# A change to a kernel

A Trainium2 kernel in raw Bass. Each change is traced through the code before it is run; then its result is given, and at the end why.

## The inputs

From the reference program:

~~~python
kernel_name = 'mk_gnn_resnorm_d2_gnn_r32_d7b6f4'
~~~

The reference program's inputs, by name, type and shape:

~~~text
x: float32 [3125, 64]
src: int32 [100000]
dst: int32 [100000]
edge_attr_16: float32 [100000, 16]
L0_gnn_W_att: float32 [64, 16]
L0_gnn_W_i: float32 [64, 64]
L0_gnn_b_i: float32 [64]
L0_gnn_W_j: float32 [64, 64]
L0_gnn_b_j: float32 [64]
L0_gnn_W_v: float32 [64, 64]
L0_gnn_b_v: float32 [64]
L0_gnn_res_dense_W: float32 [3, 64, 64]
L0_gnn_res_dense_b: float32 [3, 64]
L0_gnn_res_res_W: float32 [3, 64, 64]
L0_gnn_res_res_b: float32 [3, 64]
L0_gnn_gate: float32 [64]
L1_gnn_l1_wq: float32 [64, 128]
L1_gnn_l1_bq: float32 [128]
L1_gnn_l1_wk: float32 [64, 128]
L1_gnn_l1_bk: float32 [128]
L1_gnn_l1_wv: float32 [64, 128]
L1_gnn_l1_bv: float32 [128]
L1_gnn_l1_ws: float32 [64, 64]
L1_gnn_l1_bs: float32 [64]
L1_gnn_l2_wq: float32 [64, 128]
L1_gnn_l2_bq: float32 [128]
L1_gnn_l2_wk: float32 [64, 128]
L1_gnn_l2_bk: float32 [128]
L1_gnn_l2_wv: float32 [64, 128]
L1_gnn_l2_bv: float32 [128]
L1_gnn_l2_ws: float32 [64, 64]
L1_gnn_l2_bs: float32 [64]
~~~

## The kernel

This version passes the check below. Parts that the changes do not touch are left out, as marked.

~~~python
from contextlib import ExitStack
import concourse.bass as bass
from concourse import mybir
N = 3125
E = 100000
F = 64
R = 16
P = 125
NT = N // P
G = 8
EP = 128
EJ = -(-E // (EP * 2 * G)) * 2 * G
NG = EJ // G
SHORT = E // EP
LONGS = E - EP * SHORT
TAILG = SHORT // G
assert SHORT + 1 <= EJ and TAILG == NG - 1 and LONGS % 16 == 0
HALF = (NT + 1) // 2
HC = HALF * P
LC = HC // 5
CH = 7
LOADS = 2 * 7 + 2
BLK = 4
MW = 112
D = BLK * MW
ND = CH * D
ON = ND // MW
QN = 5
QUINTS = NT // QN
SLOTS = 28
CBUFS = 3
LEAD = 3
PART = 16
PP = PART + LEAD
LAST = 2 * CH - 1
JOIN = CH
JLEAD = -8
JPP = 21
JPART = 5
EARLY = 17
INVERT = 11
BANKS = 6
EMPTY = 2.0 ** -60
STEEP = 6e28
assert SLOTS == NT + LEAD and EARLY + 4 == JPP == NT - 4 and NT + JLEAD == EARLY
assert ND >= N and D <= 512 and MW <= P
FILLS = 50
EARLY_FILLS = 8
FILL = -(-(N * ND + 2 * EP) // (128 * FILLS))
HI = 5
LO = N // HI
LOW = LO + 7
PIECES = 3
BEHIND = 4
KC = N // 2
KEY0 = KC * (ND + 1)
EARLIER = 4 * EP
SPLIT = P // 16 * 16
BIG = 1e30
FLOOR = -1e20
HEADS = 2
EXP_LN_SET = 6
ATT = CH * NT
def build(nc, x, src, dst, edge_attr, W_att, W_i, b_i, W_j, b_j, W_v, b_v, rd_W, rd_b, rr_W, rr_b, gate,
          wq1, bq1, wk1, bk1, wv1, bv1, ws1, bs1, wq2, bq2, wk2, bk2, wv2, bv2, ws2, bs2, out):
    f32 = mybir.dt.float32
    f16 = mybir.dt.float16
    bf16 = mybir.dt.bfloat16
    i32 = mybir.dt.int32
    ALU = mybir.AluOpType
    ACT = mybir.ActivationFunctionType
    AX = mybir.AxisListType.X
    layers = [(wq1, bq1, wk1, bk1, wv1, bv1, ws1, bs1), (wq2, bq2, wk2, bk2, wv2, bv2, ws2, bs2)]
    xj_dram = nc.dram_tensor("xj_rows", [N, F], f32, kind="Internal").ap()
    cnt_dram = nc.dram_tensor("edge_counts", [128 * FILLS * FILL, 1], f32, kind="Internal").ap()
# ... lines 76 to 78 left out
    with ctx:
        ctx.enter_context(nc.allow_non_contiguous_dma(reason="short bias columns"))
        def sb(name, cols, dt=f32):
            return ctx.enter_context(nc.sbuf_tensor(name, [128, cols], dt))
        sems = {}
        def sem(name):
            if name not in sems:
                sems[name] = ctx.enter_context(nc.semaphore(name))
            return sems[name]
        T = sb("scores", SLOTS * HEADS * D)
        XH = sb("nodes_and_gaps", QN * D + ON * F)
# ... lines 90 to 97 left out
        CL = sb("counts_and_logs", CBUFS * QN * D)
        WL = sb("layer_weights", 128 + 128 + 128 + 64)
        BR = sb("bias_rows", 2 * 128 + 64)
        BC = sb("bias_columns", 19)
# ... lines 102 to 107 left out
        PS = ctx.enter_context(nc.psum_tensor("PS", [128, 8, 512], f32))
        def grid(t, a, off=0, b=None, parts=128):
            return t[0:parts, off:off + a * b].rearrange("p (a b) -> p a b", b=b)
        X = CL[0:P, 2000:2000 + (NT + 1) * F].rearrange("p (j h f) -> p j h f", h=2, f=F)
        X1 = X1t[0:P, 0:NT * F].rearrange("p (t f) -> p t f", f=F)
        H = Ht[0:P, 0:NT * F].rearrange("p (t f) -> p t f", f=F)
        BD = grid(SKt, 9, 0, 128)
        BDraw = grid(T, 9, 0, 128)
        xT2 = CL[:, 4600:4600 + HC]
        M = kTt[:, 0:HC]
        Z = qTt[:, 0:HC]
        LG = Vt[:, 0:HC]
        XA = hTt[:, 0:HC]
        XJ = T[:, 1200:1200 + HC]
# ... lines 122 to 124 left out
        def take(n):
            at[0] += n
            return at[0] - n
        def taken(n):
            o = take(n)
            return T[:, o:o + n]
        def taken16(n, dt):
            return taken((n + 1) // 2).bitcast(dt)
# ... lines 133 to 160 left out
        def col(n):
            sc[0] += n
            assert sc[0] <= 192
            return small[:, sc[0] - n:sc[0]]
# ... lines 165 to 174 left out
        AGG = X
        Ts = T[0:P, :].rearrange("p (s h d) -> p s h d", s=SLOTS, h=HEADS)
        RM, MB = (t[0:P, :].rearrange("p (h d) -> p h d", h=HEADS) for t in (Rt, MBt))
        RP = PS[0:P, 6:8, 0:D]
        C5 = [CL[0:P, r * QN * D:(r + 1) * QN * D].rearrange("p (t d) -> p t d", t=QN) for r in range(CBUFS)]
        qT, kT = qTt[:, :], kTt[:, :]
        V = Vt[0:P, :].rearrange("p (t h c) -> p t h c", t=NT, h=HEADS)
# ... lines 182 to 186 left out
        ones = SKt[0:P, o + 192:o + 224]
        O = Ht[0:MW, :].rearrange("p (t f) -> p t f", t=ON)
# ... lines 189 to 192 left out
        def rows_of(l):
            return slice(F * l, F * l + F)
        def wq_(l):
            return WL[rows_of(l), 0:128]
        def wk_(l):
            return WL[rows_of(l), 128:256]
        def wv_(l):
            return WL[rows_of(l), 256:384]
        def ws_(l):
            return WL[rows_of(l), 384:448]
        skip_and_ws = WL[:, 384:448]
        def h_(l, a, n):
            return hTt[rows_of(l), a:a + n]
        def by_vector(g, i):
            return g == LAST and i % QN in (1, 3, 4)
# ... lines 208 to 221 left out
        def pause_of(g):
            return JPP if g == JOIN else PP
        def slot_of(g, i):
            return (i + (i >= pause_of(g))) % 2
        def projects(g):
            return g - 2 if g >= 2 and g not in (JOIN, JOIN + 1) else None
        AO, DEN = PS[:, 4, 0:D], PS[:, 5, 0:D]
        lin5 = PS[:, 0:5, 0:LC]
        def qk_bank(n):
            return PS[:, n % BANKS, 0:D]
        def product(stage, a):
            return PS[:, (5 * stage + a) % 8, 0:LC]
        def cols(v, a):
            return v[:, a * LC:(a + 1) * LC]
        def five(v):
            return v.rearrange("p (a b) -> p a b", a=5)
        def edge_parts(a):
            cut = LONGS * (SHORT + 1)
            return [(slice(0, LONGS), SHORT + 1, a[0:cut]), (slice(LONGS, EP), SHORT, a[cut:E])]
        def load_features(eng, g, u):
            for q, width, rows in edge_parts(edge_attr):
                v = rows.rearrange("(p j) r -> p (j r)", p=q.stop - q.start)
                n = G * R
                if isinstance(g, int) and g == TAILG:
                    n = (width - g * G) * R
                eng.dma_start(f8[u][q, 0:n], v[:, bass.ds(g * (G * R), n)]).then_inc(sem(f"f_loaded{u}"), 16)
        def load_weights(eng, h):
            eng.wait_ge(sem("bd_zeroed"), 1)
            q = slice(64 * h, 64 * h + 64)
            for i, w in enumerate((W_i, W_j, W_v)):
                eng.dma_start(BDraw[q, i, q], w).then_inc(sem("weights_loaded"), 16)
            for i, w in ((3, rd_W), (6, rr_W)):
                eng.dma_start(BDraw[q, i:i + 3, q], w.rearrange("k g f -> g k f")).then_inc(sem("weights_loaded"), 16)
            for i, b in enumerate((b_i, b_j, b_v, gate)):
                eng.dma_start(BC[q, i:i + 1], b.rearrange("(f o) -> f o", o=1)).then_inc(sem("weights_loaded"), 16)
            for i, b in ((4, rd_b), (7, rr_b)):
                eng.dma_start(BC[q, i:i + 3], b.rearrange("k f -> f k")).then_inc(sem("weights_loaded"), 16)
        block = ctx.enter_context(nc.Block())
        @block.sync
        def _(sp):
            xv = x.rearrange("(t p) f -> p t f", p=P)
            for q in (slice(0, SPLIT), slice(SPLIT, P)):
                sp.dma_start(X[q, :, 0, :], xv[q, 0:HALF, :]).then_inc(sem("x_loaded"), 16)
                sp.dma_start(X[q, 0:NT - HALF, 1, :], xv[q, HALF:NT, :]).then_inc(sem("x_loaded"), 16)
            load_weights(sp, 0)
            sp.wait_ge(sem("edges_padded"), 2)
            for a, dest in ((src, src_i), (dst, dst_i)):
                for q, width, keys in edge_parts(a):
                    sp.dma_start(dest[q, 0:width], keys.rearrange("(p j) -> p j", p=q.stop - q.start)
                                 ).then_inc(sem("edges_loaded"), 16)
            sp.dma_start(Watt, W_att).then_inc(sem("watt_loaded"), 16)
            for u in range(2):
                load_features(sp, u, u)
            sp.wait_ge(sem("fills_set"), 1)
            for a in range(FILLS):
                if a == EARLY_FILLS:
                    sp.wait_ge(sem("xj_stored"), 32)
                sp.dma_start(cnt_fills[:, a, :], cfill).then_inc(sem("counts_cleared"), 16)
            for l, (wq, bq, wk, bk, wv, bv, ws, bs) in enumerate(layers):
                for w, dest in ((wq, wq_(l)), (wk, wk_(l)), (wv, wv_(l)), (ws, ws_(l))):
                    sp.dma_start(dest, w).then_inc(sem("layer_weights"), 16)
                for b, i in ((bq, 12 + l), (bk, 14 + l)):
                    sp.dma_start(BC[:, i:i + 1], b.rearrange("(f o) -> f o", o=1)).then_inc(sem("layer_weights"), 16)
                sp.dma_start(BR[:, 128 * l:128 * l + 128], bv.rearrange("(o f) -> o f", o=1).to_broadcast([128, 128])).then_inc(sem("layer_weights"), 16)
            sp.dma_start(BC[F:128, 16:17], layers[0][7].rearrange("(f o) -> f o", o=1)).then_inc(sem("layer_weights"), 16)
            sp.dma_start(BR[:, 256:320], layers[1][7].rearrange("(o f) -> o f", o=1).to_broadcast([128, F])).then_inc(sem("layer_weights"), 16)
            sp.wait_ge(sem("count_added"), 16 * EJ)
            def load(k):
                c, g = k // QUINTS % CH, k % QUINTS
                if k == CBUFS - 1:
                    sp.wait_ge(sem("y_ready"), 5)
                if CBUFS <= k < CH * QUINTS + CBUFS:
                    sp.wait_ge(sem("gaps_stored"), 32 * (k - CBUFS + 1))
                if k >= CBUFS:
                    sp.wait_ge(sem("scored"), QN * (k - CBUFS + 1))
                for q in (slice(0, SPLIT), slice(SPLIT, P)):
                    sp.dma_start(C5[k % CBUFS][q], cnt_rows[q, g * QN:(g + 1) * QN, c * D:(c + 1) * D]).then_inc(sem(f"count_loaded{k % CBUFS}"), 16)
            def store(k):
                c, g = k // QUINTS, k % QUINTS
                sp.wait_ge(sem("steepened"), k + 1)
                for q in (slice(0, SPLIT), slice(SPLIT, P)):
                    sp.dma_start(cnt_rows[q, g * QN:(g + 1) * QN, c * D:(c + 1) * D], C5[k % CBUFS][q]).then_inc(sem("gaps_stored"), 16)
            sp.wait_ge(sem("sum_blocks"), 1)
            for k in range(2 * CH * QUINTS):
                load(k)
                if CBUFS - 1 <= k < CH * QUINTS + CBUFS - 1:
                    store(k - CBUFS + 1)
            sp.wait_ge(sem("result_ready"), 1)
            full = N // MW
            sp.dma_start(out[0:full * MW, :].rearrange("(t p) f -> p t f", p=MW), O[:, 0:full, :]).then_inc(sem("stored"), 16)
            sp.dma_start(out[full * MW:N, :], O[0:N - full * MW, full, :]).then_inc(sem("stored"), 16)
            sp.wait_ge(sem("stored"), 32)
        @block.gpsimd
        def _(pool):
            nc.gpsimd.memset(BDraw, 0.0).then_inc(sem("bd_zeroed"), 1)
            nc.gpsimd.iota(src_i[:, SHORT:EJ], pattern=[[0, EJ - SHORT]], base=N, channel_multiplier=0).then_inc(sem("edges_padded"), 1)
            nc.gpsimd.memset(T[:, dst_o + SHORT:dst_o + EJ], 0.0).then_inc(sem("edges_padded"), 1)
            nc.gpsimd.memset(ident[:, :], 0.0).then_inc(sem("ident_zeroed"), 1)
            pool.wait_ge(sem("ident_zeroed"), 1)
            nc.gpsimd.affine_select(out=ident[:, :], in_=ident[:, :], compare_op=ALU.not_equal, fill=1.0, base=0,
                                    pattern=[[-1, 128]], channel_multiplier=1).then_inc(sem("ident_ready"), 1)
            nc.gpsimd.memset(Wblk, 0.0).then_inc(sem("wblk_zeroed"), 1)
            nc.gpsimd.memset(cfill, EMPTY).then_inc(sem("fills_set"), 1)
            nc.gpsimd.iota(iota_i, pattern=[[1, LOW]], base=0, channel_multiplier=0).then_inc(sem("iota_set"), 1)
            nc.gpsimd.memset(low, float(EARLIER)).then_inc(sem("low_set"), 1)
            pool.wait_ge(sem("low_set"), 1)
            nc.gpsimd.affine_select(out=low, in_=low, compare_op=ALU.is_gt, fill=1.0, base=EP,
                                    pattern=[[-1, 3 * EP]], channel_multiplier=1).then_inc(sem("low_ready"), 1)
            nc.gpsimd.iota(trash_i, pattern=[[EP, 2]], base=N * ND, channel_multiplier=1).then_inc(sem("trash_iota"), 1)
            def settled():
                pool.sem_inc(sem("pool_waited"), 1)
            def gather(g, u, s):
                pool.indirect_dma_start(gx[u][:, s * F:(s + 1) * F], None, xj_dram,
                                        bass.IndirectOffsetOnAxis(ap=dcur[u][:, s:s + 1], axis=0)
                                        ).then_inc(sem(f"gathered{u}"), 16)
            def scatter(h, s, index, value):
                if s % 2 == 0:
                    pool.wait_ge(sem("count_added"), 16 * G * h + 16 * s)
                    settled()
                pool.indirect_dma_start(cnt_dram, bass.IndirectOffsetOnAxis(ap=index[:, s:s + 1], axis=0),
                                        value[:, s:s + 1], None, compute_op=ALU.add
                                        ).then_inc(sem("count_added"), 16)
            def group(g, u, scatters):
                pool.wait_ge(sem("targets_staged"), g + 1)
                if scatters:
                    pool.wait_ge(sem("counts_staged"), 2 * (g - BEHIND) + 2)
                settled()
                for s in range(0, G, 2):
                    if scatters:
                        for e in range(2):
                            scatter(g - BEHIND, s + e, cidx[u], cnt[u])
                    for e in range(2):
                        gather(g, u, s + e)
            pool.wait_ge(sem("xj_stored"), 32)
            for g in range(BEHIND):
                group(g, g % 2, False)
            pool.wait_ge(sem("counts_cleared"), 16 * FILLS)
            with pool.Fori(BEHIND // 2, NG // 2) as k:
                for u in range(2):
                    group(2 * k + u, u, True)
            pool.wait_ge(sem("indexed"), 2 * NG)
            for h in range(NG - BEHIND, NG):
                for s in range(G):
                    scatter(h, s, cidx_all[:, h * G:(h + 1) * G], cnt_all[:, h * G:(h + 1) * G])
            def normalize(g):
                pool.wait_ge(sem("sums_out"), 2 * (g + 1))
                pool.wait_ge(sem("sums_inverted"), 2 * (g + 1))
                nc.gpsimd.tensor_tensor(AOn, AOn, DN, ALU.mult).then_inc(sem("normalized"), 1)
            for g in range(2 * CH):
                pool.wait_ge(sem("max_spread"), g + 1)
                for i in range(NT):
                    if not by_vector(g, i):
                        t = Ts[:, (g * NT + i) % SLOTS]
                        nc.gpsimd.tensor_tensor(t, t, MB, ALU.subtract).then_inc(sem("shifted"), 1)
                    if g == JOIN - 1 and i == 2 or projects(g + 1) is not None and i == INVERT + 3:
                        normalize(g - 1)
                if g == JOIN - 1:
                    normalize(g)
            normalize(LAST)
        @block.scalar
        def _(act):
            ssp_n, lin_n = [0], [0]
            def load_exp_ln():
                act.add_instruction(mybir.InstLoadActFuncSet(name=nc.get_next_instruction_name(), engine=mybir.EngineType.Activation, act_func_set_id=EXP_LN_SET, ins=[], outs=[]))
            load_exp_ln()
            load_weights(act, 1)
            def ssp(z):
                k = ssp_n[0]
                ssp_n[0] += 1
                act.wait_ge(sem("ssp_done"), k)
                nc.scalar.activation(LG, z, ACT.Abs).then_inc(sem("ssp_abs"), 1)
                act.wait_ge(sem("ssp_abs"), k + 1)
                nc.scalar.activation(LG, LG, ACT.Exp, scale=-1.0).then_inc(sem("ssp_exp"), 1)
                act.wait_ge(sem("ssp_exp"), k + 1)
                nc.scalar.activation(LG, LG, ACT.Ln, scale=0.5, bias=halfc[:, :]).then_inc(sem("ssp_ln"), 1)
            def lin_bias(b):
                lin_n[0] += 1
                act.wait_ge(sem("lin_done"), lin_n[0])
                act.wait_ge(sem("ssp_done"), ssp_n[0])
                nc.scalar.activation(five(Z), lin5, ACT.Identity, bias=BC[:, b:b + 1]).then_inc(sem("lin_used"), 1)
                act.wait_ge(sem("lin_used"), lin_n[0])
            act.wait_ge(sem("x_blocks"), 1)
            nc.scalar.activation(xT2[:, 0:1500].rearrange("p (a b) -> p a b", a=3), pairs[0], ACT.Copy).then_inc(sem("xT_copied"), 1)
# ... lines 405 to 430 left out
            def copy_fT(g):
                act.wait_ge(sem("fT_in_psum"), g + 1)
                act.wait_ge(sem("g_in_psum"), g)
                nc.scalar.activation(fT, PS[:, 7, 0:EP], ACT.Copy).then_inc(sem("fT_copied"), 1)
            def edge_group(g, last):
                act.wait_ge(sem("messages"), g + 1)
                nc.scalar.activation(pieces[:, 0, :], msg, ACT.Copy).then_inc(sem("piece1"), 1)
                act.wait_ge(sem("left1"), g + 1)
                nc.scalar.activation(pieces[:, 1, :], left, ACT.Copy).then_inc(sem("piece2"), 1)
                if not last:
                    copy_fT(g + 1)
# ... lines 442 to 473 left out
            def ln_act(k, rows, squares, var):
                act.wait_ge(sem("ln_centered"), k + 1)
                nc.scalar.activation(squares, rows, ACT.Square).then_inc(sem("ln_squared"), 1)
                act.wait_ge(sem("ln_var"), k + 1)
                nc.scalar.activation(var, var, ACT.Sqrt).then_inc(sem("ln_std"), 1)
# ... lines 479 to 485 left out
            def logs(k):
                act.wait_ge(sem(f"count_loaded{k % CBUFS}"), 32 * (k // CBUFS + 1))
                nc.scalar.activation(C5[k % CBUFS], C5[k % CBUFS], ACT.Ln, scale=2.0).then_inc(sem("logged"), 1)
            act.wait_ge(sem("sum_bias_set"), 1)
            def copy_q(l, c, bank):
                act.wait_ge(sem("qk_in_psum"), 2 * (CH * l + c) + 2)
                nc.scalar.activation(qT[:, c * D:(c + 1) * D], bank, ACT.Identity, scale=0.125, bias=BC[:, 12 + l:13 + l]
                                     ).then_inc(sem("q_copied"), 1)
            def copy_v(b):
                n = min(4, NT - 4 * b)
                act.wait_ge(sem("v_in_psum"), 7 + b + 1)
                nc.scalar.activation(V[:, 4 * b:4 * b + n].rearrange("p t h c -> p t (h c)"),
                                     PS[0:P, 4 + b % 2, 0:n * 128].rearrange("p (t c) -> p t c", t=n), ACT.Copy).then_inc(sem("v_copied"), 1)
            def spread(g):
                act.wait_ge(sem("max_in_psum"), g + 1)
                nc.scalar.activation(MB, PS[0:P, 6:8, 0:D], ACT.Copy).then_inc(sem("max_spread"), 1)
            def exps(g, i):
                act.wait_ge(sem("shifted_by_vector" if by_vector(g, i) else "shifted"), shifts[g, i])
                t = Ts[:, (g * NT + i) % SLOTS]
                nc.scalar.activation(t, t, ACT.Exp).then_inc(sem("weighed"), 1)
            def copy_sums(g):
                act.wait_ge(sem("weighted_sums"), (g + 1) * NT)
                act.wait_ge(sem("projected"), g)
                nc.scalar.activation(DN, DEN, ACT.Identity, bias=BC[:, 18:19]).then_inc(sem("sums_out"), 1)
                nc.scalar.activation(AOn, AO, ACT.Copy).then_inc(sem("sums_out"), 1)
            def copy_spread(g):
                act.wait_ge(sem("sums_spread"), g + 1)
                nc.scalar.activation(DN, DEN, ACT.Copy).then_inc(sem("spread_copied"), 1)
            def next_h(c):
                act.wait_ge(sem("projected"), c + 1)
                nc.scalar.activation(h_(1, c * D, D), PS[F:128, part_bank, 0:D], ACT.Identity, bias=BC[F:128, 16:17]).then_inc(sem("attended"), 1)
            def begin_max(g):
                act.wait_ge(sem("scored"), g * NT + 1)
                act.wait_ge(sem("max_spread"), g)
                nc.scalar.activation(RP, Ts[:, g * NT % SLOTS], ACT.Copy).then_inc(sem("max_begun"), 1)
            act.wait_ge(sem("bias_scaled"), 1)
            for c in range(CH):
                copy_q(0, c, qk_bank(2 * c + 1))
            for k in range(2):
                logs(k)
            for g in range(2 * CH + 1):
                if g <= LAST and g != JOIN:
                    begin_max(g)
                for i in range(NT):
                    if g:
                        exps(g - 1, i)
                    if g == JOIN:
                        if 1 <= i <= CH - 2:
                            copy_q(1, i - 1, PS[:, 2 * ((i - 1) % 2) + 1, 0:D])
                        if i == JPART + 1:
                            next_h(CH - 2)
                        if i == JPART + 3:
                            copy_q(1, CH - 2, PS[:, 3, 0:D])
                        if i == JPART + 5:
                            begin_max(g)
                    if g < JOIN and projects(g) is not None and i == PART + 2:
                        next_h(projects(g))
                    k = QUINTS * g + i // QN + 2
                    if i % QN == 2 and i < NT - QN and k < CH * QUINTS:
                        logs(k)
                if g == JOIN:
                    copy_sums(g - 1)
                    copy_spread(g - 1)
                    for b in range(5):
                        copy_v(b)
                    next_h(CH - 1)
                    copy_q(1, CH - 1, PS[:, 3, 0:D])
                    for b in (5, 6):
                        copy_v(b)
                    spread(g)
                    continue
                if g:
                    copy_sums(g - 1)
                if g <= LAST:
                    spread(g)
                if g:
                    copy_spread(g - 1)
                k = QUINTS * g + QUINTS + 1
                if k < CH * QUINTS:
                    logs(k)
            ln_act(1, O, osq, ovar)
        @block.vector
        def _(dve):
            ssp_n, lin_n = [0], [0]
            def ssp(z, dest):
                ssp_n[0] += 1
                dve.wait_ge(sem("ssp_ln"), ssp_n[0])
                nc.vector.scalar_tensor_tensor(dest, z, 0.0, LG, ALU.max, ALU.add).then_inc(sem("ssp_done"), 1)
            chain = [0]
            def link(ins):
                chain[0] += 1
                ins.then_inc(sem("vector_chain"), 1)
                dve.wait_ge(sem("vector_chain"), chain[0])
# ... lines 579 to 592 left out
            def prepare_edges():
                dve.wait_ge(sem("edges_loaded"), 64)
                nc.vector.tensor_scalar(srch_all, src_i, float(-KC), None, ALU.add).then_inc(sem("edges_ready"), 1)
                nc.vector.tensor_scalar(dsth_all, dst_i, float(-KC), None, ALU.add).then_inc(sem("edges_ready"), 1)
                nc.vector.tensor_copy(dstf_all, dst_i).then_inc(sem("vector_chain"), 1)
                chain[0] += 1
                link(nc.vector.tensor_copy(srcf_all, src_i))
                nc.vector.scalar_tensor_tensor(key_all, srcf_all, float(ND), dstf_all, ALU.mult, ALU.add).then_inc(sem("vector_chain"), 1)
                chain[0] += 1
                link(nc.vector.tensor_scalar(hi_all, srcf_all, float(LO), None, ALU.is_ge))
                for k in range(2, HI + 1):
                    link(nc.vector.scalar_tensor_tensor(hi_all, srcf_all, float(k * LO), hi_all, ALU.is_ge, ALU.add))
                nc.vector.scalar_tensor_tensor(lo_all, hi_all, float(-LO), srcf_all, ALU.mult, ALU.add).then_inc(sem("edges_ready"), 1)
                for e in range(2):
                    link(nc.vector.tensor_scalar(trash_all[:, e:EJ:2], key_all[:, e:EJ:2], -1.0, trash[:, e:e + 1], ALU.mult, ALU.add))
                nc.vector.tensor_scalar(key_all, key_all, float(-KEY0), None, ALU.add).then_inc(sem("edges_ready"), 1)
                dve.wait_ge(sem("edges_ready"), 4)
            def stage_targets(g, u):
                nc.vector.tensor_copy(dcur[u], dst_i[:, bass.ds(g * G, G)]).then_inc(sem("targets_staged"), 1)
            def stage_counts(h, u, first):
                if not first:
                    dve.wait_ge(sem("count_added"), 16 * G * (h - 1))
                nc.vector.tensor_copy(cidx[u], cidx_all[:, bass.ds(h * G, G)]).then_inc(sem("counts_staged"), 1)
                nc.vector.tensor_copy(cnt[u], cnt_all[:, bass.ds(h * G, G)]).then_inc(sem("counts_staged"), 1)
            def stage_keys(g):
                dve.wait_ge(sem("keys_in_psum"), 2 * g)
                nc.vector.tensor_copy(srch, srch_all[:, bass.ds(g * G, G)]).then_inc(sem("keys_staged"), 1)
                nc.vector.tensor_copy(dsth, dsth_all[:, bass.ds(g * G, G)]).then_inc(sem("keys_staged"), 1)
                nc.vector.tensor_copy(keyc, key_all[:, bass.ds(g * G, G)]).then_inc(sem("key_columns"), 1)
            def dedupe(g):
# ... lines 623 to 634 left out
                dve.wait_ge(sem("moved"), g + 1)
                nc.vector.scalar_tensor_tensor(cidx_all[:, sl], key_all[:, sl], float(KEY0), moved, ALU.add, ALU.add).then_inc(sem("indexed"), 1)
            def match_low(g, s, first):
                if not first:
                    dve.wait_ge(sem("tile_summed"), G * (g - 1) + s + 1)
                nc.vector.tensor_scalar(onehot[:, s, :], iota_h, los[:, s:s + 1], None, ALU.is_equal).then_inc(sem("low_matched"), 1)
# ... lines 641 to 678 left out
            dedupe(0)
            def edge_group(g, u, k, first=False, counts=None, last=False, end=False):
                if not end:
                    stage_keys(g + 1)
                compute(g, u, k, first, counts, last)
                if not end:
                    dedupe(g + 1)
# ... lines 686 to 706 left out
            nc.vector.tensor_tensor(M[:, 0:1500].rearrange("p (a b) -> p a b", a=3), M[:, 0:1500].rearrange("p (a b) -> p a b", a=3),
                                    pairs[0], ALU.add).then_inc(sem("m_part"), 1)
            nc.vector.tensor_tensor(M[:, 1500:HC], M[:, 1500:HC], PS[:, 3, 0:P], ALU.add).then_inc(sem("m_part"), 1)
            dve.wait_ge(sem("m_part"), 2)
            dve.sem_inc(sem("m_updated"), 1)
            for k in range(3):
# ... lines 713 to 716 left out
                for a in range(5):
                    dve.wait_ge(sem("block_ln"), 5 * k + a + 1)
                    nc.vector.scalar_tensor_tensor(cols(XA, a), cols(Z, a), 0.0, cols(LG, a), ALU.max, ALU.add).then_inc(sem("block_ssp"), 1)
                for a in range(5):
                    dve.wait_ge(sem("product_done"), 10 * k + 5 + a + 1)
                    nc.vector.scalar_tensor_tensor(cols(M, a), product(2 * k + 1, a), BC[:, 7 + k:8 + k], cols(M, a), ALU.add, ALU.add
                                                   ).then_inc(sem("residual_added"), 1)
            for a in range(5):
                dve.wait_ge(sem("block_ln"), 15 + a + 1)
                nc.vector.scalar_tensor_tensor(cols(XA, a), cols(M, a), 0.0, cols(LG, a), ALU.max, ALU.add).then_inc(sem("block_ssp"), 1)
            for a in range(5):
                dve.wait_ge(sem("product_done"), 30 + a + 1)
# ... lines 729 to 734 left out
            def layernorm(k, rows, total, squares, var, dest):
                over = list(rows.shape)
                link(nc.vector.tensor_reduce(total, rows, AX, ALU.add))
                link(nc.vector.tensor_scalar(total, total, 1.0 / F, None, ALU.mult))
                nc.vector.tensor_tensor(rows, rows, total.unsqueeze(2).to_broadcast(over), ALU.subtract).then_inc(sem("ln_centered"), 1)
                dve.wait_ge(sem("ln_squared"), k + 1)
                link(nc.vector.tensor_reduce(var, squares, AX, ALU.add))
                nc.vector.tensor_scalar(var, var, 1.0 / F, 1e-5, ALU.mult, ALU.add).then_inc(sem("ln_var"), 1)
                dve.wait_ge(sem("ln_std"), k + 1)
                link(nc.vector.reciprocal(var, var))
                return nc.vector.tensor_tensor(dest, rows, var.unsqueeze(2).to_broadcast(over), ALU.mult)
# ... lines 746 to 753 left out
            for h in range(HEADS):
                q = slice(F * h, F * h + F)
                nc.vector.tensor_scalar(halves[q, :], ident[q, q], 0.5, None, ALU.mult).then_inc(sem("patterns_set"), 1)
            nc.vector.memset(ones, 1.0).then_inc(sem("patterns_set"), 1)
            def copy_k(l, c, bank):
                dve.wait_ge(sem("qk_in_psum"), 2 * (CH * l + c) + 1)
                nc.vector.tensor_scalar(kT[:, c * D:(c + 1) * D], bank, BC[:, 14 + l:15 + l], None, ALU.add).then_inc(sem("k_copied"), 1)
            for c in range(CH):
                copy_k(0, c, qk_bank(2 * c))
            bv = BR[0:P, 0:128]
            for b in range(7):
                n = min(4, NT - 4 * b)
                dve.wait_ge(sem("v_in_psum"), b + 1)
                nc.vector.tensor_tensor(V[:, 4 * b:4 * b + n].rearrange("p t h c -> p t (h c)"),
                                        PS[0:P, 6 + b % 2, 0:n * 128].rearrange("p (t c) -> p t c", t=n),
                                        bv.unsqueeze(1).to_broadcast([P, n, 128]), ALU.add).then_inc(sem("v_copied"), 1)
            def steepen(k):
                dve.wait_ge(sem("logged"), k + 1)
                nc.vector.scalar_tensor_tensor(C5[k % CBUFS], C5[k % CBUFS], STEEP, C5[k % CBUFS], ALU.mult, ALU.min).then_inc(sem("steepened"), 1)
            def score(g, i):
                n = g * NT + i
                k = n // QN
                if g < CH:
                    dve.wait_ge(sem("steepened"), k + 1)
                else:
                    dve.wait_ge(sem(f"count_loaded{k % CBUFS}"), 32 * (k // CBUFS + 1))
                if n >= SLOTS:
                    dve.wait_ge(sem("weighted_sums"), n - SLOTS + 1)
                dve.wait_ge(sem("scores_in_psum"), n + 1)
                nc.vector.tensor_tensor(Ts[:, n % SLOTS], score_slot[slot_of(g, i)],
                                        C5[k % CBUFS][:, i % QN].unsqueeze(1).to_broadcast([P, HEADS, D]), ALU.add).then_inc(sem("scored"), 1)
            def running(g, i):
                n = g * NT + i
                dve.wait_ge(sem("scored"), n + 1)
                if i > 1:
                    dve.wait_ge(sem("max_run"), g * (NT - 1) + i - 1)
                if i == 1:
                    dve.wait_ge(sem("max_begun"), g + 1)
                nc.vector.tensor_tensor(RM if i == NT - 1 else RP, RP, Ts[:, n % SLOTS], ALU.max
                                        ).then_inc(sem("max_run"), 1)
            def column_max(g):
                dve.wait_ge(sem("max_moved"), g + 1)
                nc.vector.tensor_reduce(mrow.rearrange("p (h b) -> p h b", h=HEADS),
                                        PS[0:MW, 6:8, 0:BLK * P].rearrange("p h (b c) -> p h b c", b=BLK), AX, ALU.max
                                        ).then_inc(sem("max_reduced"), 1)
                dve.wait_ge(sem("max_reduced"), g + 1)
                nc.vector.tensor_scalar(mrow, mrow, FLOOR, None, ALU.max).then_inc(sem("max_ready"), 1)
            def shift(g, i):
                dve.wait_ge(sem("max_spread"), g + 1)
                t = Ts[:, (g * NT + i) % SLOTS]
                nc.vector.tensor_tensor(t, t, MB, ALU.subtract).then_inc(sem("shifted_by_vector"), 1)
            def invert(g, part):
                dve.wait_ge(sem("spread_copied"), g + 1)
                q = DN[:, part * D // 2:(part + 1) * D // 2]
                nc.vector.reciprocal(q, q).then_inc(sem("sums_inverted"), 1)
            def outputs(c):
                dve.wait_ge(sem("projected"), CH + c + 1)
                nc.vector.tensor_tensor(O[:, BLK * c:BLK * c + BLK, :], PS[0:MW, part_bank, 0:BLK * F].rearrange("p (t f) -> p t f", t=BLK),
                                        BR[0:MW, 256:320].unsqueeze(1).to_broadcast([MW, BLK, F]), ALU.add).then_inc(sem("attended"), 1)
            def score_and_run(g, i):
                score(g, i)
                if i >= 2:
                    running(g, i - 1)
                if i == NT - 1:
                    running(g, i)
                    column_max(g)
# ... lines 820 to 855 left out
        def _(pe):
            lin_n = [0]
            def lin(w, v):
                pe.wait_ge(sem("lin_used"), lin_n[0])
                lin_n[0] += 1
                for a in range(5):
                    ins = nc.tensor.matmul(PS[:, a, 0:LC], BD[:, w, :], v[:, a * LC:(a + 1) * LC], start=True, stop=True)
                ins.then_inc(sem("lin_done"), 1)
# ... lines 864 to 866 left out
            def to_features(a, name):
                for j in range(HALF):
                    ins = nc.tensor.transpose(block_at[j], a[:, j, :, :].rearrange("p h f -> p (h f)"), ident[0:P, 0:P])
                ins.then_inc(sem(name), 1)
            def to_nodes(a, name):
                for j in range(HALF):
                    ins = nc.tensor.transpose(node_at[j], a[:, j * P:(j + 1) * P], ident[:, :])
                ins.then_inc(sem(name), 1)
# ... lines 875 to 879 left out
            pe.wait_ge(sem("watt_loaded"), 16)
            nc.tensor.transpose(PS[0:R, 7, 0:F], Watt, ident[0:F, 0:F]).then_inc(sem("watt_in_psum"), 1)
            pe.wait_ge(sem("bd_ready"), 2)
            pe.wait_ge(sem("ssp_done"), 1)
# ... lines 884 to 891 left out
            def match_keys(g, b):
                pe.wait_ge(sem("keys_staged"), 2 * g + 2)
                pe.wait_ge(sem("matched"), G * g + 4 * b)
                for s in range(4 * b, 4 * b + 4):
                    o = (s - 4 * b) * EP
                    nc.tensor.matmul(PS[:, 5, o:o + EP], srch[:, s:s + 1].to_broadcast([EP, EP]), identk[:, :], start=True, stop=False)
                    ins = nc.tensor.matmul(PS[:, 5, o:o + EP], dsth[:, s:s + 1].to_broadcast([EP, EP]), identh[:, :], start=False, stop=True)
                ins.then_inc(sem("keys_in_psum"), 1)
            def turn_features(g, u, k):
                pe.wait_ge(sem(f"f_loaded{u}"), 32 * (k + 1))
                pe.wait_ge(sem("fT_copied"), g)
                nc.tensor.transpose(PS[:, 7, 0:EP], f8[u], ident[:, :]).then_inc(sem("fT_in_psum"), 1)
            def filters(g):
                pe.wait_ge(sem("fT_copied"), g + 1)
                pe.wait_ge(sem("messages"), g)
                nc.tensor.matmul(PS[:, 6, :], fT, Wblk, start=True, stop=True).then_inc(sem("g_in_psum"), 1)
            def sum_tile(g, s, first):
                pe.wait_ge(sem("low_matched"), G * g + s + 1)
                pe.wait_ge(sem("tile_spread"), HI * (G * g + s + 1))
                for b in range(HI):
                    for i in range(PIECES):
                        ins = nc.tensor.matmul(PS[:, b, 0:HI * F], onehot[:, s, b * P:b * P + 128], spread[:, s, i].rearrange("p h f -> p (h f)"),
                                               start=first and s == 0 and i == 0, stop=False, skip_group_check=True)
                ins.then_inc(sem("tile_summed"), 1)
            def edge_group(g, u, k, first, last):
                for s in range(G):
                    sum_tile(g, s, first)
                    if last:
                        continue
                    if s == 2:
                        match_keys(g + 1, 0)
                        turn_features(g + 1, 1 - u, k + u)
                    if s == 5:
                        match_keys(g + 1, 1)
                        filters(g + 1)
# ... lines 927 to 941 left out
            for k in range(3):
                for a in range(5):
                    if k:
                        pe.wait_ge(sem("residual_added"), 5 * (k - 1) + a + 1)
                    nc.tensor.matmul(product(2 * k, a), BD[:, 3 + k, :], cols(M, a), start=True, stop=True).then_inc(sem("product_done"), 1)
                for a in range(5):
                    pe.wait_ge(sem("block_ssp"), 5 * k + a + 1)
                    nc.tensor.matmul(product(2 * k + 1, a), BD[:, 6 + k, :], cols(XA, a), start=True, stop=True).then_inc(sem("product_done"), 1)
            for a in range(5):
                pe.wait_ge(sem("block_ssp"), 15 + a + 1)
                nc.tensor.matmul(product(6, a), BD[:, 2, :], cols(XA, a), start=True, stop=True).then_inc(sem("product_done"), 1)
            pe.wait_ge(sem("y_ready"), 5)
            to_nodes(Z, "y_in_psum")
# ... lines 955 to 963 left out
            for c in range(CH):
                for j, (w, copied) in enumerate(((wk_(0), "k_copied"), (wq_(0), "q_copied"))):
                    if c >= BANKS // 2:
                        pe.wait_ge(sem(copied), c - BANKS // 2 + 1)
                    nc.tensor.matmul(qk_bank(2 * c + j), w, h_(0, c * D, D), start=True, stop=True).then_inc(sem("qk_in_psum"), 1)
            for b in range(7):
                if b >= 2:
                    pe.wait_ge(sem("v_copied"), b - 1)
                for t in range(4 * b, min(4 * b + 4, NT)):
                    ins = nc.tensor.matmul(PS[0:P, 6 + b % 2, t % 4 * 128:(t % 4 + 1) * 128], h_(0, t * P, P), wv_(0), start=True, stop=True)
                ins.then_inc(sem("v_in_psum"), 1)
            pe.wait_ge(sem("q_copied"), CH)
            pe.wait_ge(sem("k_copied"), CH)
            pe.wait_ge(sem("v_copied"), 7)
            pe.wait_ge(sem("patterns_set"), 7)
            def next_qk(c, r):
                pe.wait_ge(sem("attended"), c + 1)
                for j, w in enumerate((wk_(1), wq_(1))):
                    nc.tensor.matmul(PS[:, 2 * r + j, 0:D], w, h_(1, c * D, D), start=True, stop=True).then_inc(sem("qk_in_psum"), 1)
            def next_v(b):
                if b >= 2:
                    pe.wait_ge(sem("v_copied"), 7 + b - 1)
                for t in range(4 * b, min(4 * b + 4, NT)):
                    to = PS[0:P, 4 + b % 2, t % 4 * 128:(t % 4 + 1) * 128]
                    nc.tensor.matmul(to, h_(1, t * P, P), wv_(1), start=True, stop=False)
                    ins = nc.tensor.matmul(to, ones[0:1, 0:1].to_broadcast([1, P]), BR[0:1, 128:256], start=False, stop=True)
                ins.then_inc(sem("v_in_psum"), 1)
            def scores(g, i):
                n = g * NT + i
                pause = pause_of(g)
                if n >= 2:
                    pe.wait_ge(sem("scored"), n if i == pause else n - 2 if i == pause + 1 else n - 1)
                if i == pause + 1 and projects(g) is not None:
                    pe.wait_ge(sem("attended"), g - 1)
                c = g % CH
                for h in range(HEADS):
                    q = slice(F * h, F * h + F)
                    ins = nc.tensor.matmul(score_slot[slot_of(g, i)][:, h, :], kT[q, i * P:(i + 1) * P], qT[q, c * D:(c + 1) * D], start=True, stop=True)
                ins.then_inc(sem("scores_in_psum"), 1)
            def move_max(g):
                pe.wait_ge(sem("max_run"), (g + 1) * (NT - 1))
                for q in range(BLK * HEADS):
                    ins = nc.tensor.transpose(PS[0:MW, 6 + q // BLK, q % BLK * P:(q % BLK + 1) * P], Rt[0:P, q * MW:(q + 1) * MW], ident[0:P, 0:P])
                ins.then_inc(sem("max_moved"), 1)
            def spread_max(g):
                pe.wait_ge(sem("max_ready"), g + 1)
                for q in range(BLK * HEADS):
                    ins = nc.tensor.matmul(PS[0:P, 6 + q // BLK, q % BLK * MW:(q % BLK + 1) * MW], mrow[:, q:q + 1].to_broadcast([MW, P]),
                                           ident[0:MW, 0:MW], start=True, stop=True)
                ins.then_inc(sem("max_in_psum"), 1)
# ... lines 1014 to 1031 left out
            def spread_sums(g):
                pe.wait_ge(sem("sums_out"), 2 * g + 1)
                nc.tensor.matmul(DEN, head_of, DN, start=True, stop=True).then_inc(sem("sums_spread"), 1)
            def project(g):
                c = g % CH
                pe.wait_ge(sem("normalized"), g + 1)
                if g < CH:
                    nc.tensor.matmul(PS[F:128, part_bank, 0:D], halves, AOn, start=True, stop=False)
                    nc.tensor.matmul(PS[F:128, part_bank, 0:D], ws_(0), h_(0, c * D, D), start=False, stop=True).then_inc(sem("projected"), 1)
                    return
                pe.wait_ge(sem("skip_set"), 1)
                for q in range(BLK):
                    to, a = PS[0:MW, part_bank, q * F:(q + 1) * F], c * D + q * MW
                    nc.tensor.matmul(to, AOn[:, q * MW:(q + 1) * MW], halves, start=True, stop=False)
                    ins = nc.tensor.matmul(to, hTt[:, a:a + MW], skip_and_ws, start=False, stop=True)
                ins.then_inc(sem("projected"), 1)
            def join(g):
                pe.wait_ge(sem("scored"), g * NT)
                for i in range(NT):
                    weighted(g - 1, i)
                    if i < CH - 2:
                        if i >= 2:
                            pe.wait_ge(sem("k_copied"), CH + i - 1)
                            pe.wait_ge(sem("q_copied"), CH + i - 1)
                        next_qk(i, i % 2)
                    if i == JPART:
                        pe.wait_ge(sem("k_copied"), CH + CH - 3)
                        project(g - 2)
                    if i == JPART + 2:
                        pe.wait_ge(sem("q_copied"), CH + CH - 3)
                        next_qk(CH - 2, 1)
                    if i + JLEAD >= 0:
                        if i + JLEAD == 0:
                            pe.wait_ge(sem("k_copied"), CH + CH - 1)
                            pe.wait_ge(sem("q_copied"), CH + CH - 1)
                        scores(g, i + JLEAD)
                scores(g, EARLY)
                spread_sums(g - 1)
                scores(g, EARLY + 1)
                pe.wait_ge(sem("spread_copied"), g)
                next_v(0)
                next_v(1)
                scores(g, EARLY + 2)
                next_v(2)
                next_v(3)
                scores(g, EARLY + 3)
                next_v(4)
                pe.wait_ge(sem("scored"), g * NT + JPP - 1)
                project(g - 1)
                next_qk(CH - 1, 1)
                pe.wait_ge(sem("k_copied"), 2 * CH)
                pe.wait_ge(sem("q_copied"), 2 * CH)
                scores(g, JPP)
                scores(g, JPP + 1)
                next_v(5)
                scores(g, JPP + 2)
                next_v(6)
                scores(g, JPP + 3)
                move_max(g)
                spread_max(g)
                pe.wait_ge(sem("v_copied"), 14)
            for g in range(2 * CH + 1):
                if g == JOIN:
                    join(g)
                    continue
                for i in range(LEAD):
                    if g <= LAST:
                        scores(g, i)
                for i in range(NT):
                    if g:
                        weighted(g - 1, i)
                    if projects(g) is not None and i == PART:
                        pe.wait_ge(sem("scored"), min(2 * ATT, g * NT + PP - 1))
                        project(g - 2)
                    if g <= LAST and i + LEAD < NT:
                        scores(g, i + LEAD)
                    if g <= LAST and i == NT - 2:
                        move_max(g)
                if g <= LAST:
                    spread_max(g)
                if g:
                    spread_sums(g - 1)
            project(LAST)
_INS = ['x', 'src', 'dst', 'edge_attr_16', 'L0_gnn_W_att', 'L0_gnn_W_i', 'L0_gnn_b_i', 'L0_gnn_W_j', 'L0_gnn_b_j', 'L0_gnn_W_v', 'L0_gnn_b_v', 'L0_gnn_res_dense_W', 'L0_gnn_res_dense_b', 'L0_gnn_res_res_W', 'L0_gnn_res_res_b', 'L0_gnn_gate', 'L1_gnn_l1_wq', 'L1_gnn_l1_bq', 'L1_gnn_l1_wk', 'L1_gnn_l1_bk', 'L1_gnn_l1_wv', 'L1_gnn_l1_bv', 'L1_gnn_l1_ws', 'L1_gnn_l1_bs', 'L1_gnn_l2_wq', 'L1_gnn_l2_bq', 'L1_gnn_l2_wk', 'L1_gnn_l2_bk', 'L1_gnn_l2_wv', 'L1_gnn_l2_bv', 'L1_gnn_l2_ws', 'L1_gnn_l2_bs']
_OUTS = [((3125, 64), 'float32')]
def kernel(**inputs):
# ... lines 1118 to 1123 left out
    for name in _INS:
        a = _np.ascontiguousarray(inputs[name])
        arrays[f"in_{name}_dram"] = a
        args.append(nc.dram_tensor(f"in_{name}_dram", a.shape, _mybir.dt.from_np(a.dtype), kind="ExternalInput").ap())
    for i, (shape, dtype) in enumerate(_OUTS):
        dt = _mybir.dt.from_np(_np.dtype(dtype))
        args.append(nc.dram_tensor(f"out_{i}_dram", shape, dt, kind="ExternalOutput").ap())
# ... lines 1131 to 1134 left out
~~~

## The check

Each version is built for the chip and then run in the instruction-level simulator with its race detector on. The run must end, and the outputs must be finite and agree with the reference within bounds. A version can fail by a data race, a semaphore race, a deadlock, NaN or inf, wrong values, a read of memory that it has not written, or a refusal by the build. The simulator fills memory that was never written with NaN and refuses most reads of bytes that still belong to an earlier tile. The race detector takes semaphore waits and drains, with what follows from them, as order. Queue order serves between TensorE's matmuls and transposes, except in the row-tile case below; on another engine it does not order a compute instruction's write after an earlier compute instruction's read, whatever the distance. It also counts as data races, when nothing orders them, two engines on one PSUM bank and 32-partition quadrant, reads included; two matmuls from different row tiles of one tiling mode into one bank and quadrant; and two Pool instructions in which different Q7 cores both read or both write the same 16 partitions, the cores being counted from each operand's start partition. A wait on an engine's compute instruction covers its earlier compute instructions. Most reads of SBUF or PSUM bytes last written under another tensor's name are refused, padding included.

## Change 1, to the kernel above

~~~diff
--- before.py
+++ after.py
@@ -34,15 +34,15 @@
 PP = PART + LEAD
 LAST = 2 * CH - 1
 JOIN = CH
-JLEAD = -8
+JLEAD = -11
 JPP = 21
 JPART = 5
-EARLY = 17
+EARLY = 14
 INVERT = 11
 BANKS = 6
 EMPTY = 2.0 ** -60
 STEEP = 6e28
-assert SLOTS == NT + LEAD and EARLY + 4 == JPP == NT - 4 and NT + JLEAD == EARLY
+assert SLOTS == NT + LEAD and EARLY + 7 == JPP == NT - 4 and NT + JLEAD == EARLY
 assert ND >= N and D <= 512 and MW <= P
 FILLS = 50
 EARLY_FILLS = 8
@@ -377,6 +377,11 @@
                         normalize(g - 1)
                 if g == JOIN - 1:
                     normalize(g)
+                    for b in range(7):
+                        n = min(4, NT - 4 * b)
+                        pool.wait_ge(sem("v_copied"), 7 + b + 1)
+                        v = V[:, 4 * b:4 * b + n].rearrange("p t h c -> p t (h c)")
+                        nc.gpsimd.tensor_tensor(v, v, BR[0:P, 128:256].unsqueeze(1).to_broadcast([P, n, 128]), ALU.add).then_inc(sem("v_biased"), 1)
             normalize(LAST)
         @block.scalar
         def _(act):
@@ -546,11 +551,11 @@
                 if g == JOIN:
                     copy_sums(g - 1)
                     copy_spread(g - 1)
-                    for b in range(5):
+                    for b in range(2):
                         copy_v(b)
                     next_h(CH - 1)
                     copy_q(1, CH - 1, PS[:, 3, 0:D])
-                    for b in (5, 6):
+                    for b in range(2, 7):
                         copy_v(b)
                     spread(g)
                     continue
@@ -985,8 +990,7 @@
                     pe.wait_ge(sem("v_copied"), 7 + b - 1)
                 for t in range(4 * b, min(4 * b + 4, NT)):
                     to = PS[0:P, 4 + b % 2, t % 4 * 128:(t % 4 + 1) * 128]
-                    nc.tensor.matmul(to, h_(1, t * P, P), wv_(1), start=True, stop=False)
-                    ins = nc.tensor.matmul(to, ones[0:1, 0:1].to_broadcast([1, P]), BR[0:1, 128:256], start=False, stop=True)
+                    ins = nc.tensor.matmul(to, h_(1, t * P, P), wv_(1), start=True, stop=True)
                 ins.then_inc(sem("v_in_psum"), 1)
             def scores(g, i):
                 n = g * NT + i
@@ -1068,14 +1072,14 @@
                 scores(g, EARLY)
                 spread_sums(g - 1)
                 scores(g, EARLY + 1)
+                scores(g, EARLY + 2)
                 pe.wait_ge(sem("spread_copied"), g)
                 next_v(0)
+                scores(g, EARLY + 3)
+                scores(g, EARLY + 4)
                 next_v(1)
-                scores(g, EARLY + 2)
-                next_v(2)
-                next_v(3)
-                scores(g, EARLY + 3)
-                next_v(4)
+                scores(g, EARLY + 5)
+                scores(g, EARLY + 6)
                 pe.wait_ge(sem("scored"), g * NT + JPP - 1)
                 project(g - 1)
                 next_qk(CH - 1, 1)
@@ -1083,13 +1087,16 @@
                 pe.wait_ge(sem("q_copied"), 2 * CH)
                 scores(g, JPP)
                 scores(g, JPP + 1)
+                next_v(2)
+                scores(g, JPP + 2)
+                next_v(3)
+                scores(g, JPP + 3)
+                next_v(4)
                 next_v(5)
-                scores(g, JPP + 2)
+                move_max(g)
                 next_v(6)
-                scores(g, JPP + 3)
-                move_max(g)
                 spread_max(g)
-                pe.wait_ge(sem("v_copied"), 14)
+                pe.wait_ge(sem("v_biased"), 7)
             for g in range(2 * CH + 1):
                 if g == JOIN:
                     join(g)
~~~

### Trace

1. The diff, hunk by hunk.
 - Constants: `JLEAD` goes from -8 to -11 and `EARLY` from 17 to 14; the assert becomes `EARLY + 7 == JPP`.
 - Pool: after `normalize(g)` at `g == JOIN - 1`, seven in-place adds of `BR[0:P, 128:256]` onto `V`, waiting `v_copied`, raising the new `v_biased`.
 - Scalar, `g == JOIN`: the `copy_v` split changes from 0..4 then 5, 6 to 0, 1 then 2..6, around `next_h(CH - 1)` and `copy_q(1, CH - 1, ...)`.
 - PE `next_v`: the bias matmul is removed and the first matmul gets `stop=True`; banks 4 and 5.
 - PE `join`, first part: scores `EARLY`..`EARLY + 6`, with `next_v(0)` and `next_v(1)` between.
 - PE `join`, second part: `next_v(2)`..`next_v(6)` among scores 22..24, `move_max` and `spread_max`; the last wait becomes `v_biased` 7.

2. Constants. The assert gives 14 + 7 = 21 = 25 - 4 and 25 - 11 = 14, so it holds. In `join` the loop issues `scores(g, i + JLEAD)` for i = 11..24, hence scores 0..13. The tail issues 14..20, then 21..24. All 25 tiles appear once each, in order.

3. Ring slots of `T`. Score n = 175 + i goes to slot n % 28, and `score` waits `weighted_sums` at n - 27 = 148 + i. For i = 0 that is 148, already reached in group 5. For i = 13 it is 161, while PE has issued `weighted(6, 24)`, which takes the count to 175. The later start only relaxes this.

4. PSUM pause. `slot_of(7, 19)` is 1, `slot_of(7, 20)` is 0, `slot_of(7, 21)` is 22 % 2 = 0. The wait `scored >= g * NT + JPP - 1` is 195, so score 19 has been read out before `project(g - 1)` and `next_qk(CH - 1, 1)` use banks 2 and 3. The definitions of `score_slot` and `part_bank` are left out, but this relation is unchanged.

5. Trips of the PE loop in `join(7)`. At i = 0..4 it issues `weighted(6, i)` and `next_qk(i, i % 2)`. At i = 5 it issues `project(5)`, at i = 7 `next_qk(5, 1)`. At i = 8, 9, 10 `i + JLEAD` is -3, -2, -1, so only `weighted(6, 8)`, `weighted(6, 9)` and `weighted(6, 10)` are issued. At i = 11 the order is `weighted(g - 1, i)`, which is `weighted(6, 11)`, then the waits for `k_copied` and `q_copied` at 13, then `scores(7, 0)`. Before the change `scores(7, 0)` came at i = 8.

6. What on the scalar engine depends on `scores(7, 0)`? Its loop at g = 7 does `exps(g - 1, i)` at the top of each trip. Then, at `i == JPART + 5`, it calls `begin_max(g)`. `JPART` is still 5, so this is trip 10. `begin_max(7)` starts with `act.wait_ge(sem("scored"), g * NT + 1)`, which is 176.

7. Can `scored` reach 176 at that point? Its increments come from `score(g, i)` on the vector engine, one a tile; the 176th is `score(7, 0)`. That waits `scores_in_psum` at n + 1 = 176, which only `scores(7, 0)` on PE raises. No other place issues it: the PE main loop does `join(g); continue` for g = 7, and at g = 6 its `scores` are limited to group 6. So the scalar engine stays in trip 10 until PE passes `weighted(6, 11)`.

8. Can PE pass `weighted(6, 11)`? Its body is in left-out lines. It must multiply the exponentials of tile 11 of group 6, held in `Ts[:, 161 % 28]`. Those are made by `exps(6, 11)`, which raises `weighed`, and no wait on `weighed` is printed in `join` itself, so the wait for it must lie in `weighted`. `exps(6, 11)` stands at the top of scalar trip 11, after `begin_max(7)`. At trip 10 the scalar engine has completed `exps(6, 0)`..`exps(6, 10)`, so `weighed` is 150 + 11 = 161, while tile 11 needs 162.

9. The cycle: scalar `begin_max(7)` waits for `scored` 176; vector `score(7, 0)` waits for PE `scores(7, 0)`; PE has `weighted(6, 11)` ahead of it in program order; that needs `exps(6, 11)`; the scalar engine has it behind `begin_max(7)`. The waits are blocking on each sequencer and the Trainium skill describes the ScalarE queue as strict FIFO, so nothing slips past. With `JLEAD` -8, `scores(7, 0)` followed `weighted(6, 8)`, needing only `exps(6, 8)`, which precedes trip 10. That version had two trips of margin; the new one is short by one.

10. Could the pool or vector engine break it? Pool still shifts group 6 tiles freely, but `exps` itself is on the scalar queue. The vector order is partly left out, yet no vector order can read a score PE has not written. The cycle holds on every schedule.

11. The remaining places. Pool bias: both operands are in SBUF over partitions 0..124 with shape [125, n, 128], which GpSimd may take. The reads follow `v_copied` 8..14, raised after each `copy_v`. The writes of the `BR` bias row are by DMA; the earlier PE matmul read it at the same point, and Pool's wait chain passes through PE's `v_in_psum`. Ordered.

12. Old readers of `V`: `copy_v(0)` comes after `copy_sums(6)`, which waits `weighted_sums` 175, so layer 0's sums are finished. The new reads in `weighted(7, ...)` follow `v_biased` 7.

13. Banks 4 and 5: `next_v(0)` and `next_v(1)` follow `spread_copied` 7, raised after the scalar copies of both AO and DEN. `next_v(2)` waits `v_copied` 8, from `copy_v(0)`. The scalar order 0, 1, `next_h(6)`, `copy_q`, 2..6 matches the PE order `next_v(0)`, `next_v(1)`, `project(6)`, `next_qk`, `next_v(2)`. Pool's `normalize(6)` stands ahead of its bias waits, so `project(6)` is not held by them. No second cycle here.

14. Weighing. The V rearrangement is coherent, and the bias merely moves from PE to Pool. The deciding fault is the shift of `JLEAD` with `begin_max` left at trip `JPART + 5`: the first score of the join group now needs exponential 11, which the scalar engine issues only after that score exists. The one unseen element is the `weighed` wait in `weighted`, which correctness of the kernel above requires. The forecast is a deadlock during group 7, before any output is stored.

Verdict before the run: it deadlocks (chance of passing: 4 in 100).

### Result

The version deadlocked.

~~~text
DeadlockException: Deadlock detected!
simulate(): machine quiescent with 30 timeline(s) still parked — deadlock:
  Core 0: DVE waits for PE, PE waits for ACT, ACT waits for DVE.
  The program has branches, so an instruction said to be still to come may never run.
  Core 0: DVE is stuck at I-5121 (TensorTensor, kernel.py:788): scores_in_psum (Sem222) is 175 and must be >= 176. PE I-9302 (Matmult, kernel.py:1005) would add 1, but comes 8 instructions after I-9292, where PE is stuck; 174 more instructions would add to it.
  Core 0: PE is stuck at I-9292 (Matmult, kernel.py:1024): weighed (Sem186) is 161 and must be >= 162. ACT I-2138 (Activation, kernel.py:510) would add 1, but comes 2 instructions after I-2135, where ACT is stuck; 18
~~~

## Trying a fix

Steps 6 to 9 found this: DVE lacks `scores_in_psum` 176, PE lacks `weighed` 162 and ACT sits in `begin_max(7)`; the message is cut during PE's line. The repair must put `begin_max` after `exps(6, 11)`; tying its trip to `JLEAD` keeps the shift.

~~~diff
--- before.py
+++ after.py
@@ -542,5 +542,5 @@
                         if i == JPART + 3:
                             copy_q(1, CH - 2, PS[:, 3, 0:D])
-                        if i == JPART + 5:
+                        if i == 2 - JLEAD:
                             begin_max(g)
                     if g < JOIN and projects(g) is not None and i == PART + 2:
~~~

`begin_max(7)` moves to trip 13, so `exps(6, 11)` is issued before ACT waits for `scored` 176, with the former two-trip margin. The vector engine may wait longer at `running(7, 1)` for `max_begun`, but `exps` up to 13 need only Pool's shifts. The printed tail, the bank reuse and Pool's bias waits show no second cycle. The left-out vector order in the join group is the main risk. Chance of passing: 85 in 100.

The patched version passed the check.

The patched version passed, which confirms that ACT no longer waits for `scored` 176 ahead of `exps(6, 11)`; it was not run on a chip. The patch cures the cycle and keeps the later `JLEAD`. "The repair must put `begin_max` after `exps(6, 11)`" is too strong: PE could instead issue `scores(7, 0)` before `weighted(6, 11)`. "`exps` up to 13 need only Pool's shifts" leaves something out: from tile 3 on those shifts stand behind `normalize(5)`, which waits for the vector engine's `invert(5)`. The place of `invert(5)` is in left-out lines; the run shows no cycle through it.

## Why change 1 failed

The deciding rule comes from the code's waits and the in-order ScalarE queue that the Trainium skill states: a wait must not stand ahead of work, on its own queue, that the awaited result needs. With `JLEAD` -8, `scores(7, 0)` needed exponentials only up to tile 8, all ahead of trip 10; that protected the passing kernel. A chip would hang in the same way (not run).

The trace in hindsight. The forecast of the deadlock was right. Steps 5 to 9 decided it, by setting the trip numbers of PE against those of the scalar engine, and they hold. The margin of two trips at -8 and the shortfall of one at -11 both recount correctly.

Step 8 rested on the left-out body of `weighted` for the wait on `weighed`; the message shows that wait. The patched version keeps the Pool bias adds and the new `next_v` order of steps 11 to 13 and passes, so no fault there shows in the simulator.

To carry over. When a change delays an instruction on one engine's queue, list the work that now stands ahead of it there. If that work needs a result of another in-order engine, the result must not stand, on that engine's queue, behind a wait that only the delayed instruction can lead to being met.
